# A change to a kernel

A Trainium2 kernel in Tile for eight cores. Each change is traced through the code before it is run; then its result is given, and at the end why.

## The inputs

From the reference program:

~~~python
kernel_name = 'mk_flamingo_gated_d1_seqx_r8_89dc6f'
~~~

The reference program's inputs, by name, type and shape, before any split over the cores:

~~~text
x: bfloat16 [8, 100, 256]
ctx_2048: bfloat16 [8, 1444, 256]
g_xattn: bfloat16 [1]
g_ffn: bfloat16 [1]
L0_xattn_Wq: bfloat16 [256, 2048]
L0_xattn_Wk: bfloat16 [256, 2048]
L0_xattn_Wv: bfloat16 [256, 2048]
L0_xattn_Wo: bfloat16 [2048, 256]
L0_ffn_gate_w: bfloat16 [64, 256]
L0_ffn_w_gate: bfloat16 [64, 176, 256]
L0_ffn_w_up: bfloat16 [64, 176, 256]
L0_ffn_w_down: bfloat16 [64, 256, 176]
L0_ffn_sh_gate: bfloat16 [352, 256]
L0_ffn_sh_up: bfloat16 [352, 256]
L0_ffn_sh_down: bfloat16 [256, 352]
~~~

## The kernel

This version passes the check below.

~~~python
import math
import concourse.bass as bass
import concourse.tile as tile
from concourse import mybir
from concourse.masks import make_identity
F32 = mybir.dt.float32
BF16 = mybir.dt.bfloat16
ACT = mybir.ActivationFunctionType
ALU = mybir.AluOpType
AX = mybir.AxisListType
CORES = ("core_a", "core_b", "hbm")
S, D, NK, H, HD = 100, 256, 1444, 16, 128
E, F, EL, FS = 64, 176, 8, 352
CAP = 150
KT = 12
KLAST = NK - 11 * 128
GH = 4
GN = GH * S
FT = EL * F // 128
HI = 1e18
LN_HI = math.log(HI)
SPLIT = ((0, 64), (64, 36))
def input_shard_spec():
    return {
        "x": (CORES, None, None),
        "ctx_2048": (CORES, None, None),
        "L0_ffn_w_gate": (CORES, None, None),
        "L0_ffn_w_up": (CORES, None, None),
        "L0_ffn_w_down": (CORES, None, None),
    }
def kernel(tc, ins, outs):
    nc = tc.nc
    out = outs[0]
    with (
        tc.sbuf_pool(name="big", bufs=1) as big,
        tc.sbuf_pool(name="work", bufs=2) as work,
        tc.psum_pool(name="ps_s", bufs=4) as ps_s,
        tc.psum_pool(name="ps_o", bufs=1) as ps_o,
        tc.psum_pool(name="ps_m", bufs=2) as ps_m,
    ):
        x_sb = big.tile([S, D], BF16, name="x_sb")
        ctx = big.tile([128, KT, D], BF16, name="ctx")
        ctx_d = ins["ctx_2048"][0]
        wq = [big.tile([128, 2, 512], BF16, name=f"wq{g}") for g in range(4)]
        wk0 = big.tile([128, 2, 512], BF16, name="wk0")
        wkT = [big.tile([128, GH, D], BF16, name=f"wkT{i}") for i in range(4)]
        wv = big.tile([128, 2, H * HD], BF16, name="wv")
        wo = big.tile([128, H, D], BF16, name="wo")
        wq_d = ins["L0_xattn_Wq"][:, :].rearrange("(k p) n -> p k n", p=128)
        wk_d = ins["L0_xattn_Wk"][:, :].rearrange("(k p) n -> p k n", p=128)
        wv_d = ins["L0_xattn_Wv"][:, :].rearrange("(k p) n -> p k n", p=128)
        wo_d = ins["L0_xattn_Wo"][:, :].rearrange("(h p) n -> p h n", p=128)
        def cols(g):
            return slice(g * 512, (g + 1) * 512)
        def ctx_load(eng, a, b):
            eng.dma_start(ctx[:, a:b, :], ctx_d[a * 128 : b * 128, :].rearrange("(k p) d -> p k d", p=128))
        ones = big.tile([128, 512], BF16, name="ones")
        nc.vector.memset(ones[:, 0:128], 1.0)
        nc.vector.memset(ones[:, 128:512], 1.0)
        nc.vector.memset(ctx[32:64, 11, :], 0.0)
        nc.vector.memset(ctx[64:128, 11, :], 0.0)
        nc.sync.dma_start(x_sb[:], ins["x"][0])
        nc.scalar.dma_start(wk0[:], wk_d[:, :, cols(0)])
        nc.sync.dma_start(wq[0][:], wq_d[:, :, cols(0)])
        ctx_load(nc.scalar, 0, 4)
        nc.scalar.preload_act_table_set("natural_log_exp_and_others")
        ctx_load(nc.sync, 4, 8)
        ctx_load(nc.sync, 8, 11)
        nc.sync.dma_start(ctx[0:KLAST, 11, :], ctx_d[11 * 128 : NK, :])
        for g in range(1, 4):
            nc.sync.dma_start_transpose(wkT[g][:], ins["L0_xattn_Wk"][:, cols(g)])
            nc.sync.dma_start(wq[g][:], wq_d[:, :, cols(g)])
            if g == 1:
                gsc = big.tile([128, 2], BF16, name="gsc")
                nc.sync.dma_start(gsc[:, 0:1], ins["g_xattn"][:].unsqueeze(0).to_broadcast([128, 1]))
                nc.sync.dma_start(gsc[:, 1:2], ins["g_ffn"][:].unsqueeze(0).to_broadcast([128, 1]))
                nc.sync.dma_start(wv[:, :, 0:1024], wv_d[:, :, 0:1024])
                nc.sync.dma_start(wo[:, 0:8, :], wo_d[:, 0:8, :])
        nc.sync.dma_start(wv[:, :, 1024:2048], wv_d[:, :, 1024:2048])
        nc.sync.dma_start(wo[:, 8:16, :], wo_d[:, 8:16, :])
        wgT = big.tile([128, 2, EL * F], BF16, name="wgT")
        wuT = big.tile([128, 2, EL * F], BF16, name="wuT")
        wd = big.tile([128, 2, EL * F], BF16, name="wd")
        shgT = big.tile([128, 2, FS], BF16, name="shgT")
        shuT = big.tile([128, 2, FS], BF16, name="shuT")
        shd = big.tile([128, 2, FS], BF16, name="shd")
        gwb = big.tile([128, 2, E], BF16, name="gwb")
        for m in range(2):
            nc.sync.dma_start(
                wd[:, m, :].rearrange("p (e f) -> p e f", e=EL),
                ins["L0_ffn_w_down"][:, m * 128 : (m + 1) * 128, :].rearrange("e p f -> p e f"),
            )
        nc.sync.dma_start(shd[:], ins["L0_ffn_sh_down"][:, :].rearrange("(k p) f -> p k f", p=128))
        nc.sync.dma_start_transpose(gwb[:], ins["L0_ffn_gate_w"][:, :])
        for t, nm in ((wgT, "L0_ffn_w_gate"), (wuT, "L0_ffn_w_up")):
            nc.sync.dma_start_transpose(t[:], ins[nm][:, :, :].rearrange("e f d -> (e f) d"))
        for t, nm in ((shgT, "L0_ffn_sh_gate"), (shuT, "L0_ffn_sh_up")):
            nc.sync.dma_start_transpose(t[:], ins[nm][:, :])
        eps = big.tile([S, 1], F32, name="eps")
        nc.gpsimd.memset(eps[:], 1e-5)
        mhalf = big.tile([S, 1], F32, name="mhalf")
        nc.gpsimd.memset(mhalf[:], -0.5)
        idf = big.tile([128, 128], F32, name="idf")
        idb = big.tile([128, 128], BF16, name="idb")
        make_identity(nc, idb[:])
        nc.gpsimd.tensor_copy(idf[:], idb[:])
        onef = big.tile([128, 1], F32, name="onef")
        nc.vector.memset(onef[:], 1.0)
        pre = big.tile([1, 1], F32, name="pre")
        ctxT = big.tile([128, 2, KT * 128], BF16, name="ctxT")
        qkT = big.tile([128, 2, H * S], BF16, name="qkT")
        wdT = big.tile([128, FT, D], BF16, name="wdT")
        shdT = big.tile([128, 3, D], BF16, name="shdT")
        gwT = big.tile([128, 2, E], F32, name="gwT")
        xT_k = [big.tile([128, 8, SPLIT[0][1]], BF16, name=f"xT_k{k}") for k in range(2)]
        xT_1 = big.tile([128, 8, 2, SPLIT[1][1]], BF16, name="xT_1")
        w_all = big.tile([E, 2 * S], BF16, name="w_all")
        y_all = [big.tile([128, 8, 2 * n], BF16, name=f"y_all{i}") for i, (_, n) in enumerate(SPLIT)]
        fin_all = big.tile([S, 8, D], BF16, name="fin_all")
        xT_own = big.tile([128, 2, S], BF16, name="xT_own")
        wT_own = big.tile([E, 2 * S], BF16, name="wT_own")
        y_own = [big.tile([128, 8, 2 * n], BF16, name=f"y_own{i}") for i, (_, n) in enumerate(SPLIT)]
        fin_own = big.tile([S, D], BF16, name="fin_own")
        x1 = big.tile([S, D], F32, name="x1")
        cnt = big.tile([1, 4], F32, name="cnt")
        wba = [big.tile([128, 8 * n], BF16, name=f"wba{i}") for i, (_, n) in enumerate(SPLIT)]
        pbuf = [big.tile([128, KT, GN], BF16, name=f"pbuf{i}") for i in range(2)]
        def norm_scale(src, t0=0, n=S):
            st = work.tile([S, 6], F32, name="bnst")
            mv = work.tile([S, 2], F32, name="bnmv")
            rs = work.tile([S, 1], F32, name="bnrs")
            ts_ = slice(t0, t0 + n)
            nc.vector.bn_stats(st[ts_, :], src[ts_, :])
            nc.vector.bn_aggr(mv[ts_, :], st[ts_, :])
            nc.scalar.activation(rs[ts_, :], mv[ts_, 1:2], ACT.Ln, bias=eps[ts_, :])
            nc.scalar.activation(rs[ts_, :], rs[ts_, :], ACT.Exp, scale=-0.5)
            return mv, rs
        def norm_scale_slow(src, t0, n):
            st = work.tile([S, 6], F32, name="bnst")
            mv = work.tile([S, 2], F32, name="bnmv")
            rs = work.tile([S, 1], F32, name="bnrs")
            ts_ = slice(t0, t0 + n)
            nc.vector.bn_stats(st[ts_, :], src[ts_, :])
            nc.vector.bn_aggr(mv[ts_, :], st[ts_, :])
            nc.vector.tensor_scalar(rs[ts_, :], mv[ts_, 1:2], 1e-5, None, ALU.add)
            nc.gpsimd.tensor_tensor(rs[ts_, :], rs[ts_, :], mhalf[ts_, :], ALU.pow)
            return mv, rs
        def norm_apply(src, dst, sc, t0=0, n=S, step=D):
            mv, rs = sc
            ts_ = slice(t0, t0 + n)
            for a in range(0, D, step):
                nc.vector.tensor_scalar(
                    dst[ts_, a : a + step], src[ts_, a : a + step], mv[ts_, 0:1], rs[ts_, :], ALU.subtract, ALU.mult
                )
        def mtile(shape, dt, name):
            return ps_m.tile(shape, dt, name=name, tag="m")
        def otile(i):
            return lambda shape, dt, name: ps_o.tile(shape, dt, name=name, tag=f"ot{i}")
        def stile(shape, dt, name):
            return ps_s.tile(shape, dt, name=name, tag="s")
        cc_cm = tc.collective(
            replica_groups=[list(range(8))],
            shared_outs=[xT_k[0][:], xT_k[1][:], xT_1[:], w_all[:], y_all[0][:], y_all[1][:], fin_all[:]],
            sems=8,
        )
        cpv, cps = nc.vector.tensor_copy, nc.scalar.copy
        ORDER = {mybir.EngineType.PE, mybir.EngineType.Activation, mybir.EngineType.DVE}
        with cc_cm as cc:
            xn = big.tile([S, D], BF16, name="xn")
            norm_apply(x_sb, xn, norm_scale(x_sb))
            for p in pbuf:
                nc.gpsimd.memset(p[32:64, 11, :], 0.0)
                nc.gpsimd.memset(p[64:128, 11, :], 0.0)
            emat = big.tile([E, 8, 128], BF16, name="emat")
            nc.gpsimd.memset(emat[:], 1.0)
            nc.gpsimd.affine_select(
                out=emat[:], in_=emat[:], pattern=[[128, 8], [1, 128]], compare_op=ALU.is_ge, fill=0.0, base=0,
                channel_multiplier=-16,
            )
            nc.gpsimd.affine_select(
                out=emat[:], in_=emat[:], pattern=[[-128, 8], [-1, 128]], compare_op=ALU.is_ge, fill=0.0, base=15,
                channel_multiplier=16,
            )
            before = big.tile([E, E], BF16, name="before")
            nc.gpsimd.memset(before[:], 0.0)
            for r in range(1, 8):
                nc.gpsimd.tensor_add(before[:, 8 * r : E], before[:, 8 * r : E], idb[0:E, 0 : E - 8 * r])
            tri = big.tile([S, S], BF16, name="tri")
            nc.gpsimd.memset(tri[:], 1.0)
            nc.gpsimd.affine_select(
                out=tri[:], in_=tri[:], pattern=[[1, S]], compare_op=ALU.is_ge, fill=0.0, base=0,
                channel_multiplier=-1,
            )
            tg = big.tile([128, 2], F32, name="tg")
            xnT = big.tile([128, 2, S], BF16, name="xnT")
            qT = [None] * 4
            def tanh_g():
                e = big.tile([128, 2], F32, name="tge")
                d = big.tile([128, 2], F32, name="tgd")
                nc.vector.tensor_scalar(e[:], gsc[:], -2.0, None, ALU.mult)
                nc.vector.scalar_tensor_tensor(e[:], gsc[:], 2.0, e[:], ALU.mult, ALU.min)
                nc.scalar.activation(e[:], e[:], ACT.Exp)
                nc.vector.tensor_scalar(d[:], e[:], 1.0, None, ALU.add)
                nc.vector.reciprocal(d[:], d[:])
                nc.vector.tensor_scalar(e[:], e[:], -1.0, 1.0, ALU.mult, ALU.add)
                nc.vector.tensor_mul(d[:], d[:], e[:])
                nc.vector.tensor_scalar(e[:], gsc[:], 0.0, None, ALU.is_ge)
                nc.vector.tensor_scalar(e[:], e[:], 2.0, -1.0, ALU.mult, ALU.add)
                nc.vector.tensor_mul(tg[:], d[:], e[:])
            def warm(n):
                pt = stile([128, 512], F32, "pwarm")
                for i in range(n):
                    nc.tensor.matmul(pt[:, 0:128], ones[:, 0:128], ones[:, 0:128], start=True, stop=True)
            def xn_tr():
                pt = stile([128, 2, 128], BF16, "ptx")
                for k in range(2):
                    nc.tensor.transpose(pt[:, k, 0:S], xn[:, k * 128 : (k + 1) * 128], idb[0:S, 0:S])
                cpv(xnT[:], pt[:, :, 0:S])
            def prep_w(g, cp=cpv, mid=None):
                step = 2 if g == 0 else GH
                for j0 in range(0, GH, step):
                    pw = (stile if g == 0 else mtile)([128, 8, 128], BF16, "pw")
                    for j in range(j0, j0 + step):
                        for k in range(2):
                            nc.tensor.transpose(pw[:, j * 2 + k, :], wk0[:, k, j * HD : (j + 1) * HD], idb[:])
                    cp(
                        wkT[g][:, j0 : j0 + step, :],
                        pw[:, 2 * j0 : 2 * (j0 + step), :].rearrange("p (j k) d -> p j (k d)", k=2),
                    )
                    if mid and j0 == 0:
                        mid()
            def prep_q(g):
                qT[g] = work.tile([128, GN], BF16, name="qT")
                step = 2 if g == 0 else GH
                for j0 in range(0, GH, step):
                    pq = (stile if g == 0 else mtile)([128, GN], F32, "pq")
                    for j in range(j0, j0 + step):
                        for k in range(2):
                            nc.tensor.matmul(
                                pq[:, j * S : (j + 1) * S], wq[g][:, k, j * HD : (j + 1) * HD], xnT[:, k, :],
                                start=(k == 0), stop=(k == 1),
                            )
                    c = slice(j0 * S, (j0 + step) * S)
                    (cpv if j0 == 0 else cps)(qT[g][:, c], pq[:, c])
            def prep_k(g, k, cp=cpv):
                pk = mtile([128, GN], F32, "pk")
                for j in range(GH):
                    w = wkT[g][:, j, :]
                    nc.tensor.matmul(
                        pk[:, j * S : (j + 1) * S], w[:, k * 128 : (k + 1) * 128],
                        qT[g][:, j * S : (j + 1) * S], start=True, stop=True,
                    )
                cp(qkT[:, k, g * GN : (g + 1) * GN], pk[:])
            def ctx_tr(k0, n, cp):
                pt = stile([128, 2, n * 128], BF16, "ptc")
                for j in range(n):
                    for k in range(2):
                        nc.tensor.transpose(
                            pt[:, k, j * 128 : (j + 1) * 128], ctx[:, k0 + j, k * 128 : (k + 1) * 128], idb[:]
                        )
                cp(ctxT[:, :, k0 * 128 : (k0 + n) * 128], pt[:])
            def score(g, kt):
                sc = stile([128, 512], F32, "sc")
                r = 128 if kt < 11 else KLAST
                for k in range(2):
                    nc.tensor.matmul(
                        sc[:, 0:GN], ctxT[:, k, kt * 128 : (kt + 1) * 128],
                        qkT[:, k, g * GN : (g + 1) * GN], start=(k == 0), stop=(k == 1),
                    )
                return nc.scalar.activation(pbuf[g % 2][0:r, kt, :], sc[0:r, 0:GN], ACT.Exp, scale=HD**-0.5)
            ots = {}
            def pv(g, kt):
                if kt == 0:
                    ots[g] = [ps_o.tile([128, 512], F32, name=f"ot{m}") for m in range(2)]
                for m in range(2):
                    nc.tensor.matmul(
                        ots[g][m][:, 0:GN], ctx[:, kt, m * 128 : (m + 1) * 128], pbuf[g % 2][:, kt, :],
                        start=(kt == 0), stop=(kt == KT - 1),
                    )
            s6s, rls, lnls, oTs, uTs = {}, {}, {}, {}, {}
            def den_sum(g):
                p = pbuf[g % 2]
                s6 = work.tile([128, 6, GN], BF16, name="s6", bufs=1)
                nc.vector.tensor_add(s6[:], p[:, 0:6, :], p[:, 6:12, :])
                nc.vector.tensor_add(s6[:, 0:3, :], s6[:, 0:3, :], s6[:, 3:6, :])
                nc.vector.tensor_add(s6[:, 3, :], s6[:, 0, :], s6[:, 1, :])
                nc.vector.tensor_add(s6[:, 4, :], s6[:, 2, :], s6[:, 3, :])
                s6s[g] = s6
            def den_early(g, i):
                p = pbuf[g % 2]
                add = nc.vector.tensor_add
                if i == 2:
                    s6 = s6s[g] = work.tile([128, 4, GN], BF16, name="s6e", bufs=1)
                    add(s6[:, 0:3, :], p[:, 0:3, :], p[:, 3:6, :])
                s6 = s6s[g]
                if i == 3:
                    add(s6[:, 0:2, :], s6[:, 0:2, :], p[:, 6:8, :])
                    add(s6[:, 0, :], s6[:, 0, :], s6[:, 1, :])
                if i == 4:
                    add(s6[:, 3, :], p[:, 8, :], p[:, 9, :])
                    add(s6[:, 2, :], s6[:, 2, :], s6[:, 3, :])
                    add(s6[:, 0, :], s6[:, 0, :], s6[:, 2, :])
                if i == 6:
                    add(s6[:, 3, :], p[:, 10, :], p[:, 11, :])
                    add(s6[:, 1, :], s6[:, 0, :], s6[:, 3, :])
            def den(g):
                pr = mtile([128, GN], F32, "pr")
                nc.tensor.matmul(pr[:], ones[:, 0:128], s6s[g][:, 4 if g < 3 else 1, :], start=True, stop=True)
                lnl = work.tile([128, GN], F32, name="lnl")
                nc.scalar.activation(lnl[:], pr[:], ACT.Ln)
                rls[g] = work.tile([128, GN], F32, name="rl")
                nc.scalar.activation(rls[g][:], lnl[:], ACT.Exp, scale=-1.0)
                lnls[g] = lnl
            def check(g):
                lnl = lnls[g]
                okt = work.tile([1, GN], BF16, name="okt", bufs=1)
                nc.vector.tensor_scalar(okt[:], rls[g][0:1, :], HI, None, ALU.is_le)
                nc.vector.scalar_tensor_tensor(
                    okt[:], lnl[0:1, :], LN_HI, okt[:], ALU.is_le, ALU.mult, accum_out=cnt[:, g : g + 1]
                )
            def evict_o(g):
                oTs[g] = [work.tile([128, GN], BF16, name=f"oT{m}") for m in range(2)]
                cpv(oTs[g][0][:], ots[g][0][:, 0:GN])
                cps(oTs[g][1][:], ots[g][1][:, 0:GN])
            def u_mm(g):
                uTs[g] = work.tile([128, GN], BF16, name="uT")
                pu = mtile([128, GN], F32, "pu")
                for j in range(GH):
                    h = g * GH + j
                    for m in range(2):
                        nc.tensor.matmul(
                            pu[:, j * S : (j + 1) * S], wv[:, m, h * HD : (h + 1) * HD],
                            oTs[g][m][:, j * S : (j + 1) * S], start=(m == 0), stop=(m == 1),
                        )
                nc.vector.tensor_mul(uTs[g][:], pu[:], rls[g][:])
            pxs = {}
            def px_mm(g):
                pxs[g] = mtile([S, D], F32, "px")
                for j in range(GH):
                    nc.tensor.matmul(
                        pxs[g][:], uTs[g][:, j * S : (j + 1) * S], wo[:, g * GH + j, :],
                        start=(j == 0), stop=(j == GH - 1),
                    )
            def px_add(g):
                nc.vector.scalar_tensor_tensor(
                    x1[:], pxs[g][:], tg[0:S, 0:1], x_sb[:] if g == 0 else x1[:], ALU.mult, ALU.add
                )
            def heads(ap):
                return ap.rearrange("p (j t) -> p j t", j=GH)
            def part(hf):
                t0, n = SPLIT[hf]
                return t0, n, slice(t0, t0 + n), slice(0, GH * n)
            def pv_p(hf, kt):
                t0, n, ts_, c = part(hf)
                if kt == 0:
                    if hf == 0:
                        ots[3, 0] = [ps_o.tile([128, 512], F32, name=f"ot{m}") for m in range(2)]
                    else:
                        ots[3, 1] = [stile([128, 512], F32, f"otp{m}") for m in range(2)]
                for m in range(2):
                    nc.tensor.matmul(
                        heads(ots[3, hf][m][:, c]), ctx[:, kt, m * 128 : (m + 1) * 128],
                        heads(pbuf[1][:, kt, :])[:, :, ts_], start=(kt == 0), stop=(kt == KT - 1),
                    )
            def evict_p(hf):
                t0, n, ts_, c = part(hf)
                oTs[3, hf] = [work.tile([128, GN], BF16, name=f"oT{m}") for m in range(2)]
                cpv(oTs[3, hf][0][:, c], ots[3, hf][0][:, c])
                cps(oTs[3, hf][1][:, c], ots[3, hf][1][:, c])
            def u_p(hf):
                t0, n, ts_, c = part(hf)
                uTs[3, hf] = work.tile([128, GN], BF16, name="uT")
                pu = mtile([128, GN], F32, "pu")
                for j in range(GH):
                    h = 3 * GH + j
                    for m in range(2):
                        nc.tensor.matmul(
                            pu[:, j * n : (j + 1) * n], wv[:, m, h * HD : (h + 1) * HD],
                            oTs[3, hf][m][:, j * n : (j + 1) * n], start=(m == 0), stop=(m == 1),
                        )
                nc.vector.tensor_mul(heads(uTs[3, hf][:, c]), heads(pu[:, c]), heads(rls[3][:])[:, :, ts_])
            def px_p(hf):
                t0, n, ts_, c = part(hf)
                pxs[3, hf] = stile([S, D], F32, "pxp")
                for j in range(GH):
                    nc.tensor.matmul(
                        pxs[3, hf][ts_, :], uTs[3, hf][:, j * n : (j + 1) * n], wo[:, 3 * GH + j, :],
                        start=(j == 0), stop=(j == GH - 1),
                    )
            def px_add_p(hf):
                t0, n, ts_, c = part(hf)
                nc.vector.scalar_tensor_tensor(
                    x1[ts_, :], pxs[3, hf][ts_, :], tg[ts_, 0:1], x1[ts_, :], ALU.mult, ALU.add
                )
            def tr_d(t0, cp, mk=stile):
                n = min(4, FT - t0)
                pt = mk([128, 4, 2, 128], BF16, "ptd")
                for j in range(n):
                    for k in range(2):
                        nc.tensor.transpose(
                            pt[:, j, k, :], wd[:, k, :].rearrange("p (c t) -> p c t", t=FT)[:, :, t0 + j], idb[:]
                        )
                def ev(cp):
                    cp(wdT[:, t0 : t0 + n, :], pt[:, 0:n, :, :].rearrange("p j k d -> p j (k d)"))
                if cp is None:
                    return ev
                ev(cp)
            def tr_shd():
                pt = mtile([128, 3, 256], BF16, "pts2")
                for j in range(3):
                    r = 128 if j < 2 else 96
                    for k in range(2):
                        nc.tensor.transpose(
                            pt[0:r, j, k * 128 : (k + 1) * 128], shd[:, k, j * 128 : j * 128 + r], idb[:]
                        )
                def ev(cp):
                    cp(shdT[:, 0:2, :], pt[:, 0:2, :])
                    cp(shdT[0:96, 2, :], pt[0:96, 2, :])
                return ev
            with tc.manual_schedule(engines=ORDER):
                warm(26)
                prep_w(0, cps, xn_tr)
                prep_q(0)
                ctx_tr(0, 2, cpv)
                prep_k(0, 0, cps)
                prep_k(0, 1)
                ctx_tr(2, 2, cps)
                ctx_tr(4, 4, cpv)
                for kt in range(4):
                    score(0, kt)
                score(0, 4)
                score(0, 5)
                ctx_tr(8, 4, cpv)
                prep_q(1)
                score(0, 6)
                score(0, 7)
                prep_k(1, 0)
                score(0, 8)
                score(0, 9)
                prep_k(1, 1)
                score(0, 10)
                score(0, 11)
                tanh_g()
                for g in range(3):
                    for i in range(6):
                        score(g + 1, 2 * i)
                        score(g + 1, 2 * i + 1)
                        if i == 0 and g > 0:
                            u_mm(g - 1)
                        pv(g, 2 * i)
                        pv(g, 2 * i + 1)
                        if i == 0:
                            den_sum(g)
                        if g == 2 and 2 <= i <= 4:
                            den_early(3, i)
                        if i == 1 and g > 0:
                            px_mm(g - 1)
                            px_add(g - 1)
                        if i == 2 and g < 2:
                            prep_q(g + 2)
                        if i == 3 and g < 2:
                            prep_k(g + 2, 0)
                        if i == 4 and g < 2:
                            prep_k(g + 2, 1)
                        if i == 3:
                            den(g)
                            if g < 2:
                                check(g)
                    evict_o(g)
                tr_d(0, cps)
                den_early(3, 6)
                check(2)
                for kt in range(3):
                    pv_p(0, kt)
                den(3)
                lc = mtile([S, 16], F32, "lc")
                for j in range(GH):
                    nc.tensor.matmul(
                        lc[:, j : j + 1], s6s[3][:, 1, j * S : (j + 1) * S], ones[:, 0:1], start=True, stop=True
                    )
                ok = work.tile([S, 6], F32, name="ok", bufs=1)
                nc.vector.tensor_scalar(ok[:, 0:GH], lc[:, 0:GH], 1.0 / HI, None, ALU.is_ge)
                nc.vector.scalar_tensor_tensor(
                    ok[:, 0:GH], lc[:, 0:GH], HI, ok[:, 0:GH], ALU.is_le, ALU.mult, accum_out=ok[:, 5:6]
                )
                nc.scalar.mul(gwT[:], gwb[:], 0.5)
                for kt in range(3, 6):
                    pv_p(0, kt)
                u_mm(2)
                pf = mtile([1, 4], F32, "pf")
                nc.tensor.matmul(pf[:, 0:1], ok[:, 5:6], onef[0:S, :], start=True, stop=True)
                nc.vector.tensor_copy(cnt[:, 3:4], pf[:, 0:1])
                tot = work.tile([1, 1], F32, name="tot")
                nc.vector.reduce_sum(tot[:], cnt[:], axis=AX.X)
                flag = work.tile([1, 1], mybir.dt.int32, name="flag")
                nc.vector.tensor_scalar(flag[:], tot[:], -1.0, float(S * H), ALU.mult, ALU.add)
                for kt in range(6, KT):
                    pv_p(0, kt)
                evict_p(0)
                for kt in range(3):
                    pv_p(1, kt)
                fv = nc.values_load(flag[:], min_val=0, max_val=S * H)
                u_p(0)
                px_mm(2)
                px_add(2)
                px_p(0)
                with tc.If(fv > 0):
                    cpv(x1[:], x_sb[:])
                    with tc.For_i(0, H, 1) as h:
                        srow = work.tile([S, 3, 482], F32, name="srow", bufs=1)
                        prow = work.tile([S, NK], BF16, name="prow", bufs=1)
                        mx = work.tile([S, 4], F32, name="mx")
                        for c in range(3):
                            w = 482 if c < 2 else NK - 964
                            sc = ps_o.tile([128, 512], F32, name="scx", tag="ot0")
                            for k in range(2):
                                nc.tensor.matmul(
                                    sc[0:S, 0:w], qkT[:, k, bass.ds(h * S, S)],
                                    ctxT[:, k, c * 482 : c * 482 + w], start=(k == 0), stop=(k == 1),
                                )
                            cpv(srow[:, c, 0:w], sc[0:S, 0:w])
                        sflat = srow[:].rearrange("p c n -> p (c n)")[:, 0:NK]
                        nc.vector.reduce_max(mx[:, 0:1], sflat, axis=AX.X)
                        nc.vector.tensor_scalar(mx[:, 1:2], mx[:, 0:1], -(HD**-0.5), None, ALU.mult)
                        nc.scalar.activation(
                            prow[:], sflat, ACT.Exp, scale=HD**-0.5, bias=mx[:, 1:2], accum_out=mx[:, 2:3]
                        )
                        nc.vector.reciprocal(mx[:, 3:4], mx[:, 2:3])
                        px_ = pbuf[0]
                        for k0 in range(0, KT, 6):
                            pt = ps_o.tile([128, 8, 128], BF16, name="ptp", tag="ot1")
                            for kt in range(k0, k0 + 6):
                                r = 128 if kt < 11 else KLAST
                                nc.tensor.transpose(
                                    pt[0:r, kt - k0, 0:S], prow[:, kt * 128 : kt * 128 + r], idb[0:S, 0:S]
                                )
                            n = 6 if k0 == 0 else 5
                            cpv(px_[:, k0 : k0 + n, 0:S], pt[:, 0:n, 0:S])
                            if n == 5:
                                cpv(px_[0:KLAST, 11, 0:S], pt[0:KLAST, 5, 0:S])
                        oT = work.tile([128, 2, S], BF16, name="oTx", bufs=1)
                        for m in range(2):
                            po = mtile([128, S], F32, "pox")
                            for kt in range(KT):
                                r = 128 if kt < 11 else KLAST
                                nc.tensor.matmul(
                                    po[:], ctx[0:r, kt, m * 128 : (m + 1) * 128], px_[0:r, kt, 0:S],
                                    start=(kt == 0), stop=(kt == KT - 1),
                                )
                            cpv(oT[:, m, :], po[:])
                        pu = mtile([128, S], F32, "pux")
                        for m in range(2):
                            nc.tensor.matmul(
                                pu[:], wv[:, m, bass.ds(h * HD, HD)], oT[:, m, :], start=(m == 0), stop=(m == 1)
                            )
                        uT = work.tile([128, S], BF16, name="uTx", bufs=1)
                        cpv(uT[:], pu[:])
                        px = mtile([S, D], F32, "pxz")
                        nc.tensor.matmul(px[:], uT[:], wo[:, bass.ds(h, 1), :], start=True, stop=True)
                        dx = work.tile([S, D], F32, name="dxx", bufs=1)
                        nc.vector.tensor_scalar(dx[:], px[:], mx[:, 3:4], tg[0:S, 0:1], ALU.mult, ALU.mult)
                        nc.vector.tensor_add(x1[:], x1[:], dx[:])
                    nc.vector.memset(pxs[3, 0][:], 0.0)
                    for m in range(2):
                        nc.vector.memset(ots[3, 1][m][:], 0.0)
                    nc.vector.memset(pbuf[1][:], 0.0)
                    nc.vector.memset(rls[3][:], 0.0)
                xn2 = big.tile([S, D], F32, name="xn2")
                xnf = big.tile([128, 2, S], F32, name="xnf")
                px_add_p(0)
                for kt in range(3, KT):
                    pv_p(1, kt)
                sc0 = norm_scale(x1, *SPLIT[0])
                evict_p(1)
                nc.scalar.activation(pre[:], onef[0:1, :], ACT.Silu)
                norm_apply(x1, xn2, sc0, *SPLIT[0], 128)
                tr_d(4, cps, otile(0))
                u_p(1)
                pt = [stile([128, 128], F32, f"ptx{k}") for k in range(2)]
                n = SPLIT[0][1]
                for k in range(2):
                    nc.tensor.transpose(pt[k][:, 0:n], xn2[0:n, k * 128 : (k + 1) * 128], idf[0:n, 0:n])
                    cpv(xT_own[:, k, 0:n], pt[k][:, 0:n])
                    cc.remote_dma_broadcast_einops(
                        xT_k[k][:], xT_own[:, k, 0:n], remote_sem=cc.sems[7 if k == 0 else 0],
                        repeat="R p t -> S p R t",
                    )
                ev_wd8 = tr_d(8, None, otile(1))
                px_p(1)
                px_add_p(1)
                sc1 = norm_scale_slow(x1, *SPLIT[1])
                ev_shd = tr_shd()
                def second_tokens():
                    pt = [otile(k)([128, 128], F32, f"pty{k}") for k in range(2)]
                    n = SPLIT[1][0]
                    for k in range(2):
                        nc.tensor.transpose(pt[k][:, 0:S], xn2[:, k * 128 : (k + 1) * 128], idf[0:S, 0:S])
                    for k in range(2):
                        cps(xnf[:, k, :], pt[k][:, 0:S])
                        cpv(xT_own[:, k, n:S], pt[k][:, n:S])
                    cc.remote_dma_broadcast_einops(
                        xT_1[:], xT_own[:, :, n:S], remote_sem=cc.sems[6], repeat="R p k t -> S p R k t"
                    )
                msk = big.tile([S, E], BF16, name="msk")
                wgt = big.tile([S, E], F32, name="wgt")
                plg = mtile([S, E], F32, "plg")
                def logits():
                    for k in range(2):
                        nc.tensor.matmul(plg[:], xnf[:, k, :], gwT[:, k, :], start=(k == 0), stop=(k == 1))
                def route():
                    lg = big.tile([S, E], F32, name="lg")
                    cpv(lg[:], plg[:])
                    top = big.tile([S, 8], F32, name="top")
                    ex = big.tile([S, E], F32, name="ex")
                    zs = big.tile([S, 1], F32, name="zs")
                    th = big.tile([S, E], F32, name="th")
                    nc.vector.max(top[:], lg[:])
                    nc.scalar.activation(th[:], lg[:], ACT.Tanh, bias=top[:, 0:1], scale=-1.0)
                    yield
                    rest = big.tile([S, E], F32, name="rest")
                    nc.vector.memset(top[:, 6:8], 3.0e38)
                    nc.vector.match_replace(rest[:], top[:], lg[:], -3.0e38)
                    nc.vector.tensor_scalar(ex[:], th[:], 1.0, None, ALU.add)
                    nc.vector.tensor_tensor(msk[:], rest[:], lg[:], ALU.not_equal)
                    nc.vector.reciprocal(ex[:], ex[:])
                    nc.vector.scalar_tensor_tensor(
                        ex[:], th[:], 1.0, ex[:], ALU.subtract, ALU.mult, accum_out=zs[:]
                    )
                    em = big.tile([S, E], F32, name="em")
                    ts = big.tile([S, 1], F32, name="ts")
                    nc.vector.scalar_tensor_tensor(em[:], ex[:], 1.0, msk[:], ALU.mult, ALU.mult, accum_out=ts[:])
                    yield
                    den = big.tile([S, 1], F32, name="den")
                    nc.vector.scalar_tensor_tensor(den[:], zs[:], 1e-20, ts[:], ALU.mult, ALU.add)
                    rden = big.tile([S, 1], F32, name="rden")
                    nc.vector.reciprocal(rden[:], den[:])
                    nc.vector.tensor_scalar(wgt[:], em[:], rden[:], tg[0:S, 1:2], ALU.mult, ALU.mult)
                    yield
                def route_send():
                    pwt = mtile([E, 256], F32, "pwt")
                    nc.tensor.transpose(pwt[:, 0:S], wgt[:], idf[0:S, 0:S])
                    nc.tensor.matmul(pwt[:, 128 : 128 + S], msk[:], tri[:], start=True, stop=True)
                    cpv(
                        wT_own[:].rearrange("e (i t) -> e i t", i=2),
                        pwt[:].rearrange("e (i t) -> e i t", i=2)[:, :, 0:S],
                    )
                    cc.remote_dma_broadcast_einops(
                        w_all[:], wT_own[:], remote_sem=cc.sems[1], rearrange="R (S e) t -> S (R e) t"
                    )
                hsh = big.tile([128, 3, S], BF16, name="hsh")
                psh = []
                def pgu(j):
                    o = 0 if j < 2 else 2
                    return psh[j // 2][:, (j - o) * 2 * S : (j - o + 1) * 2 * S].rearrange("p (i t) -> p i t", i=2)
                def shared_mm(j):
                    if not psh:
                        psh.extend(ps_o.tile([128, 512], F32, name=f"psh{i}", tag=f"ot{i}") for i in range(2))
                    r = 128 if j < 2 else 96
                    for i, wt in enumerate((shgT, shuT)):
                        for k in range(2):
                            nc.tensor.matmul(
                                pgu(j)[0:r, i, :], wt[:, k, j * 128 : j * 128 + r], xT_own[:, k, :],
                                start=(k == 0), stop=(k == 1),
                            )
                def shared_ev(j):
                    r = 128 if j < 2 else 96
                    sg = work.tile([128, S], BF16, name="sgs")
                    nc.scalar.activation(sg[0:r, :], pgu(j)[0:r, 0, :], ACT.Silu)
                    nc.vector.tensor_mul(hsh[0:r, j, :], pgu(j)[0:r, 1, :], sg[0:r, :])
                z = big.tile([S, D], F32, name="z")
                def shared_down():
                    pz = mtile([S, D], F32, "pz")
                    for j in range(3):
                        r = 128 if j < 2 else 96
                        nc.tensor.matmul(pz[:], hsh[0:r, j, :], shdT[0:r, j, :], start=(j == 0), stop=(j == 2))
                    nc.vector.scalar_tensor_tensor(z[:], pz[:], tg[0:S, 1:2], x1[:], ALU.mult, ALU.add)
                cc.wait_inc(cc.sems[7], 16, acquire=[xT_k[0][:]])
                cc.wait_inc(cc.sems[0], 16, acquire=[xT_k[1][:]])
                thr = big.tile([E, 1], F32, name="thr")
                wkeep = big.tile([E, S], BF16, name="wkeep")
                def xv(hf, k):
                    return xT_k[k][:] if hf == 0 else xT_1[:, :, k, :]
                def v(ap):
                    return ap.rearrange("p (r t) -> p r t", r=8)
                h0a = [big.tile([128, FT, 8 * SPLIT[0][1]], BF16, name="h0a")]
                h1s, yps = {}, {}
                gu, banks = {}, []
                def gate_up_mm(hf, ft, mid=None):
                    t0, n = SPLIT[hf]
                    N = 8 * n
                    if not banks:
                        banks.extend(stile([128, 512], F32, f"gu{i}") for i in range(4))
                    pg_, pu_ = banks[ft % 2], banks[2 + ft % 2]
                    pair = ((pg_, wgT), (pu_, wuT)) if hf == 0 else ((pu_, wuT), (pg_, wgT))
                    order = [(d, k) for d in pair for k in range(2)]
                    if hf == 0 and ft == 0:
                        order.sort(key=lambda dk: dk[1])
                    for i, ((dst, wt), k) in enumerate(order):
                        if i == 2 and mid:
                            mid()
                        nc.tensor.matmul(
                            v(dst[:, 0:N]), wt[:, k, :].rearrange("p (c t) -> p c t", t=FT)[:, :, ft], xv(hf, k),
                            start=(k == 0), stop=(k == 1),
                        )
                    gu[hf, ft] = (pg_, pu_)
                def gate_up_ev(hf, ft):
                    N = 8 * SPLIT[hf][1]
                    pg_, pu_ = gu.pop((hf, ft))
                    sg = work.tile([128, 512], BF16, name="sg", bufs=3)
                    if hf == 1:
                        uw = work.tile([128, 512], BF16, name="uw")
                        nc.vector.tensor_mul(uw[:, 0:N], pu_[:, 0:N], wba[hf][:])
                        nc.scalar.activation(sg[:, 0:N], pg_[:, 0:N], ACT.Silu)
                        h1s[hf, ft] = work.tile([128, 512], BF16, name="h1", bufs=6)
                        nc.vector.tensor_mul(h1s[hf, ft][:, 0:N], uw[:, 0:N], sg[:, 0:N])
                        return
                    nc.scalar.activation(sg[:, 0:N], pg_[:, 0:N], ACT.Silu)
                    up = pu_
                    if 4 <= ft <= 7:
                        up = work.tile([128, 512], BF16, name="uw")
                        nc.scalar.copy(up[:, 0:N], pu_[:, 0:N])
                    return lambda: nc.vector.tensor_mul(h0a[hf][:, ft, :], up[:, 0:N], sg[:, 0:N])
                def weights():
                    cc.wait_inc(cc.sems[1], 16, acquire=[w_all[:]])
                    pc = mtile([E, 4], F32, "pc")
                    nc.tensor.matmul(pc[:, 0:1], before[:], w_all[:, 2 * S - 1 : 2 * S], start=True, stop=True)
                    nc.vector.tensor_scalar(thr[:], pc[:, 0:1], -1.0, float(CAP), ALU.mult, ALU.add)
                    nc.vector.scalar_tensor_tensor(
                        wkeep[:], w_all[:, S : 2 * S], thr[:], w_all[:, 0:S], ALU.is_le, ALU.mult
                    )
                def weights_spread(hf):
                    t0, n = SPLIT[hf]
                    pb = mtile([128, 512], F32, "pb")
                    for r in range(8):
                        nc.tensor.matmul(
                            pb[:, r * n : (r + 1) * n], emat[:, r, :], wkeep[:, t0 : t0 + n], start=True, stop=True
                        )
                    cps(wba[hf][:], pb[:, 0 : 8 * n])
                def weigh(hf, ft):
                    N = 8 * SPLIT[hf][1]
                    h1s[hf, ft] = work.tile([128, 512], BF16, name="h1", bufs=6)
                    nc.vector.tensor_mul(h1s[hf, ft][:, 0:N], h0a[hf][:, ft, :], wba[hf][:])
                def down(hf, ft):
                    N = 8 * SPLIT[hf][1]
                    if ft == 0:
                        yps[hf] = [ps_o.tile([128, 512], F32, name=f"yps{m}", tag=f"ot{m}") for m in range(2)]
                    for m in range(2):
                        nc.tensor.matmul(
                            yps[hf][m][:, 0:N], wdT[:, ft, m * 128 : (m + 1) * 128], h1s[hf, ft][:, 0:N],
                            start=(ft == 0), stop=(ft == FT - 1),
                        )
                def y_send(hf):
                    N = 8 * SPLIT[hf][1]
                    yo = y_own[hf][:].rearrange("p r (m t) -> p r m t", m=2)
                    cpv(yo[:, :, 0, :], v(yps[hf][0][:, 0:N]))
                    cps(yo[:, :, 1, :], v(yps[hf][1][:, 0:N]))
                    cc.remote_dma_broadcast_einops(
                        y_all[hf][:], y_own[hf][:], remote_sem=cc.sems[2 + hf], rearrange="R p S f -> S p R f"
                    )
                def sum_y(hf):
                    n = SPLIT[hf][1]
                    cc.wait_inc(cc.sems[2 + hf], 16, acquire=[y_all[hf][:]])
                    t4 = big.tile([128, 4, 2 * n], F32, name="t4")
                    nc.gpsimd.tensor_tensor(t4[:], y_all[hf][:, 0:4, :], y_all[hf][:, 4:8, :], ALU.add)
                    nc.gpsimd.tensor_tensor(t4[:, 0:2, :], t4[:, 0:2, :], t4[:, 2:4, :], ALU.add)
                    nc.gpsimd.tensor_tensor(t4[:, 0, :], t4[:, 0, :], t4[:, 1, :], ALU.add)
                    return t4
                def acc_y(hf, t4=None):
                    t0, n = SPLIT[hf]
                    ts_ = slice(t0, t0 + n)
                    ms = [slice(m * 128, (m + 1) * 128) for m in range(2)]
                    acc = [mtile([S, 128], F32, f"acc{m}") for m in range(2)]
                    if t4 is not None:
                        for m in range(2):
                            nc.tensor.transpose(acc[m][ts_, :], t4[:, 0, m * n : (m + 1) * n], idf[:])
                            nc.vector.tensor_add(fin_own[ts_, ms[m]], acc[m][ts_, :], z[ts_, ms[m]])
                    else:
                        for m in range(2):
                            nc.tensor.matmul(acc[m][ts_, :], idf[0:S, ts_], z[:, ms[m]], start=True, stop=False)
                        cc.wait_inc(cc.sems[2 + hf], 16, acquire=[y_all[hf][:]])
                        y3 = big.tile([128, 3, 2 * n], BF16, name="y3")
                        nc.vector.tensor_add(y3[:], y_all[hf][:, 2:5, :], y_all[hf][:, 5:8, :])
                        for src, k in ((y_all[hf], 2), (y3, 3)):
                            for m in range(2):
                                for r in range(k):
                                    nc.tensor.matmul(
                                        acc[m][ts_, :], src[:, r, m * n : (m + 1) * n], idb[:],
                                        start=False, stop=(k == 3 and r == 2),
                                    )
                        cpv(fin_own[ts_, ms[0]], acc[0][ts_, :])
                        cps(fin_own[ts_, ms[1]], acc[1][ts_, :])
                    cc.remote_dma_broadcast_einops(
                        fin_all[t0 : t0 + n, :, :], fin_own[t0 : t0 + n, :], remote_sem=cc.sems[4 + hf],
                        repeat="R p f -> S p R f",
                    )
                    cc.wait_inc(cc.sems[4 + hf], 16, acquire=[fin_all[t0 : t0 + n, :, :]])
                    nc.sync.dma_start(
                        out[:, t0 : t0 + n, :].rearrange("r p f -> p r f"), fin_all[t0 : t0 + n, :, :]
                    )
                steps = route()
                mids = {3: logits}
                for ft in range(FT):
                    gate_up_mm(0, ft, mids.get(ft))
                    if ft == 6:
                        shared_mm(0)
                        shared_mm(1)
                        route_send()
                        shared_mm(2)
                    mul = gate_up_ev(0, ft)
                    if ft == 8:
                        weights()
                    if ft == 9:
                        weights_spread(0)
                    if ft == 0:
                        ev_wd8(cps)
                        mul()
                        norm_apply(x1, xn2, sc1, *SPLIT[1], 128)
                        continue
                    if ft == 2:
                        second_tokens()
                    if 3 <= ft <= 5:
                        next(steps)
                    if ft == 4:
                        ev_shd(cps)
                        cc.wait_inc(cc.sems[6], 16, acquire=[xT_1[:]])
                    if ft < 10:
                        mul()
                    if 7 <= ft <= 8:
                        shared_ev(ft - 7)
                    if ft == 8:
                        shared_ev(2)
                for ft in range(4):
                    weigh(0, ft)
                mul()
                for ft in range(FT):
                    if ft + 4 < FT:
                        weigh(0, ft + 4)
                    down(0, ft)
                    if ft == 3:
                        shared_down()
                    if ft == 6:
                        weights_spread(1)
                y_send(0)
                t4 = sum_y(0)
                for ft in range(FT + 3):
                    if ft < FT:
                        gate_up_mm(1, ft)
                        gate_up_ev(1, ft)
                    if ft >= 3:
                        down(1, ft - 3)
                    if ft == 7:
                        acc_y(0, t4)
                y_send(1)
                acc_y(1)
~~~

## The check

Each version is built for the chip and then run in the instruction-level simulator with its race detector on. The run must end, and the outputs must be finite and agree with the reference within bounds. A version can fail by a data race, a semaphore race, a deadlock, NaN or inf, wrong values, a read of memory that it has not written, or a refusal by the build. The simulator fills memory that was never written with NaN and refuses most reads of bytes that still belong to an earlier tile. Tile gives a tile its slot at its first write; tiles of one tag take their slots in the order in which the code first writes them, while other ready work may be reordered; a deadlock over slots is found when the kernel is built.

## Change 1, to the kernel above

~~~diff
--- before.py
+++ after.py
@@ -83,19 +83,20 @@
         wd = big.tile([128, 2, EL * F], BF16, name="wd")
         shgT = big.tile([128, 2, FS], BF16, name="shgT")
         shuT = big.tile([128, 2, FS], BF16, name="shuT")
-        shd = big.tile([128, 2, FS], BF16, name="shd")
+        shdT = big.tile([128, 3, D], BF16, name="shdT")
         gwb = big.tile([128, 2, E], BF16, name="gwb")
         for m in range(2):
             nc.sync.dma_start(
                 wd[:, m, :].rearrange("p (e f) -> p e f", e=EL),
                 ins["L0_ffn_w_down"][:, m * 128 : (m + 1) * 128, :].rearrange("e p f -> p e f"),
             )
-        nc.sync.dma_start(shd[:], ins["L0_ffn_sh_down"][:, :].rearrange("(k p) f -> p k f", p=128))
         nc.sync.dma_start_transpose(gwb[:], ins["L0_ffn_gate_w"][:, :])
         for t, nm in ((wgT, "L0_ffn_w_gate"), (wuT, "L0_ffn_w_up")):
             nc.sync.dma_start_transpose(t[:], ins[nm][:, :, :].rearrange("e f d -> (e f) d"))
         for t, nm in ((shgT, "L0_ffn_sh_gate"), (shuT, "L0_ffn_sh_up")):
             nc.sync.dma_start_transpose(t[:], ins[nm][:, :])
+        nc.sync.dma_start_transpose(shdT[:, 0:2, :], ins["L0_ffn_sh_down"][:, 0:256])
+        nc.sync.dma_start_transpose(shdT[0:96, 2, :], ins["L0_ffn_sh_down"][:, 256:FS])
         eps = big.tile([S, 1], F32, name="eps")
         nc.gpsimd.memset(eps[:], 1e-5)
         mhalf = big.tile([S, 1], F32, name="mhalf")
@@ -110,7 +111,6 @@
         ctxT = big.tile([128, 2, KT * 128], BF16, name="ctxT")
         qkT = big.tile([128, 2, H * S], BF16, name="qkT")
         wdT = big.tile([128, FT, D], BF16, name="wdT")
-        shdT = big.tile([128, 3, D], BF16, name="shdT")
         gwT = big.tile([128, 2, E], F32, name="gwT")
         xT_k = [big.tile([128, 8, SPLIT[0][1]], BF16, name=f"xT_k{k}") for k in range(2)]
         xT_1 = big.tile([128, 8, 2, SPLIT[1][1]], BF16, name="xT_1")
@@ -392,10 +392,13 @@
                 nc.vector.scalar_tensor_tensor(
                     x1[ts_, :], pxs[3, hf][ts_, :], tg[ts_, 0:1], x1[ts_, :], ALU.mult, ALU.add
                 )
-            def tr_d(t0, cp, mk=stile):
+            ptds = {}
+            def tr_d(t0, cp, mk=stile, part=range(4)):
                 n = min(4, FT - t0)
-                pt = mk([128, 4, 2, 128], BF16, "ptd")
-                for j in range(n):
+                if part[0] == 0:
+                    ptds[t0] = mk([128, 4, 2, 128], BF16, "ptd")
+                pt = ptds[t0]
+                for j in range(part[0], min(n, part[-1] + 1)):
                     for k in range(2):
                         nc.tensor.transpose(
                             pt[:, j, k, :], wd[:, k, :].rearrange("p (c t) -> p c t", t=FT)[:, :, t0 + j], idb[:]
@@ -405,18 +408,6 @@
                 if cp is None:
                     return ev
                 ev(cp)
-            def tr_shd():
-                pt = mtile([128, 3, 256], BF16, "pts2")
-                for j in range(3):
-                    r = 128 if j < 2 else 96
-                    for k in range(2):
-                        nc.tensor.transpose(
-                            pt[0:r, j, k * 128 : (k + 1) * 128], shd[:, k, j * 128 : j * 128 + r], idb[:]
-                        )
-                def ev(cp):
-                    cp(shdT[:, 0:2, :], pt[:, 0:2, :])
-                    cp(shdT[0:96, 2, :], pt[0:96, 2, :])
-                return ev
             with tc.manual_schedule(engines=ORDER):
                 warm(26)
                 prep_w(0, cps, xn_tr)
@@ -503,7 +494,9 @@
                 u_p(0)
                 px_mm(2)
                 px_add(2)
+                tr_d(4, None, otile(0), range(0, 2))
                 px_p(0)
+                tr_d(4, None, otile(0), range(2, 4))(cps)
                 with tc.If(fv > 0):
                     cpv(x1[:], x_sb[:])
                     with tc.For_i(0, H, 1) as h:
@@ -574,7 +567,7 @@
                 evict_p(1)
                 nc.scalar.activation(pre[:], onef[0:1, :], ACT.Silu)
                 norm_apply(x1, xn2, sc0, *SPLIT[0], 128)
-                tr_d(4, cps, otile(0))
+                ev_wd8 = tr_d(8, None, otile(1))
                 u_p(1)
                 pt = [stile([128, 128], F32, f"ptx{k}") for k in range(2)]
                 n = SPLIT[0][1]
@@ -585,11 +578,9 @@
                         xT_k[k][:], xT_own[:, k, 0:n], remote_sem=cc.sems[7 if k == 0 else 0],
                         repeat="R p t -> S p R t",
                     )
-                ev_wd8 = tr_d(8, None, otile(1))
                 px_p(1)
                 px_add_p(1)
                 sc1 = norm_scale_slow(x1, *SPLIT[1])
-                ev_shd = tr_shd()
                 def second_tokens():
                     pt = [otile(k)([128, 128], F32, f"pty{k}") for k in range(2)]
                     n = SPLIT[1][0]
@@ -821,7 +812,6 @@
                     if 3 <= ft <= 5:
                         next(steps)
                     if ft == 4:
-                        ev_shd(cps)
                         cc.wait_inc(cc.sems[6], 16, acquire=[xT_1[:]])
                     if ft < 10:
                         mul()
~~~

### Trace

1. The diff, in order.
 - Loads: `shd` (128×2×352 bf16) goes. `shdT` is declared earlier. Its plain load goes, and two `dma_start_transpose` calls are appended to the sync queue, into `shdT[:, 0:2, :]` and `shdT[0:96, 2, :]`.
 - The later `shdT` declaration goes.
 - `tr_d` gains `part=range(4)` and the dictionary `ptds`, so one PSUM tile can be filled in two calls.
 - `tr_shd` goes, with its `m`-tag tile `pts2`.
 - `tr_d(4, ...)` in tag `ot0` moves before `tc.If`, split around `px_p(0)`.
 - `tr_d(8, ...)` in tag `ot1` moves to before `u_p(1)`.
 - `ev_shd = tr_shd()` and `ev_shd(cps)` go.

2. Shapes of the first new transpose. The removed load read `L0_ffn_sh_down` with `"(k p) f -> p k f"`, p=128, into [128,2,352], so the tensor is [256, 352]. Columns 0:256 give a [256, 256] source. The destination `shdT[:, 0:2, :]` is [128, 2, 256]. `wkT[g]` takes [256, 512] into [128, 4, 256], so column c lands at partition c%128, block c//128. The result is shdT[p, j, d] = sh_down[d, j*128+p]. The removed code wrote `pt[0:r, j, k*128:(k+1)*128]` from `shd[:, k, j*128:...]`, which is the same layout. Values agree.

3. The second new transpose. The source is columns 256:352, [256, 96]; the destination is [96, 256] on partitions 0 to 95. Dtype is 2 bytes and 96 is a multiple of 16. The byte offset in the partition is 2*256*2 = 1024, a multiple of 32 past the tile base. Is a 96-wide source legal? Every earlier transpose has a source row of 256 or 512 elements. The Trainium skill's DMA page says that a DRAM input with fewer than 128 in the free dim is smaller than one xbar tile, and that software can fall back to a rearranged pattern, inefficient but working. The builder's handling is not printed. If it falls back, 96×256 = 24,576 two-byte elements go over 96 partitions; k=16, so about 1,536 per engine, far below 65,535. This is the one operand whose acceptance the printed lines do not settle; nothing shown forbids it.

4. Does anything read shdT bytes that no one writes? `shared_down` takes `hsh[0:r, j, :]` and `shdT[0:r, j, :]` with r = 128, 128, 96. Blocks 0 and 1 come whole from the first DMA, block 2 rows 0 to 95 from the second. Rows 96 to 127 of block 2 are never read. The wait formerly made through `shd`, the PE and `ev_shd(cps)` becomes the tracked dependency of the matmul on the DMA write to a pool tile.

5. Two transposing streams? Both new calls are on `nc.sync`, as is every other transpose in the kernel, so they share a stream. Transposes beside remote sends are a hazard, but remote sends from this core are serialized against its transposes by the framework, and the first send, `xT_k[0]`, is late. It can only be delayed. Remote receives beside a core's transposes were a question already with `shuT` last in the queue; the change adds no remote send.

6. `tr_d` by hand, FT = 8*176/128 = 11.
 - `tr_d(0, cps)`: n=4, part[0]=0, new tile from `stile`, j in 0..3, evicted to wdT[0:4].
 - `tr_d(4, None, otile(0), range(0, 2))`: n=4, new tile, j in range(0, min(4,2)) = 0,1; its returned `ev` is dropped.
 - `tr_d(4, None, otile(0), range(2, 4))`: part[0]=2, `pt = ptds[4]`, j in range(2, min(4,4)) = 2,3; the returned `ev` is called with `cps`, writing wdT[4:8] after all eight transposes.
 - `tr_d(8, None, otile(1))`: n=3, j in 0..2; `ev` reads `pt[:, 0:3]` only.
 The parameter `part` hides the function `part(hf)` only inside `tr_d`, which does not call it. All eleven blocks of wdT are written.

7. Slot `ot0` (bufs=1), 4*2*128*2 = 2048 bytes, one bank. Before it: `ots[3, 0][0]`, filled by `pv_p(0, 0..11)` and read by `cpv` in `evict_p(0)`. That eviction stands before `u_p(0)`, hence before the first moved transpose, so the PE waits on a DVE instruction that precedes in order. Next tenant: `scx` inside the If, or `pty0`. Could the If hold `scx` behind an unreleased `ptd`? The last reader is `(cps)` on the line before `tc.If(fv > 0)`, so the release stands outside and ahead of it.

8. Does splitting the fill hurt the bank? `px_p(0)` writes an `s`-tag tile, another bank. A bf16 PE transpose clears bank bits but never accumulates, and `ot0` has no open group: `pv_p(0, ·)` stopped at kt=11. Each output is 128 elements at unit step, so pairs are aligned words. The ACT read waits for the PE writes under bank tracking.

9. Slot `ot1`. `ots[3, 0][1]` is read by `cps` in `evict_p(0)`; `ptp` lives inside the If. Then the moved `tr_d(8)` fills it, and `ev_wd8(cps)` drains it at `ft == 0`. The next tenant is `pty1` in `second_tokens`, at `ft == 2`. Between the new place and ft 0, `u_p(1)` uses `m`, and `ptx0/1`, `pxp` and `gu0..3` use `s`. No instruction wants `ot1` early, so no ring forms.

10. `m` slots without `pts2`. The order is now `pu`(u_p(1)), `plg`, `pwt`, `pc`, `pb`, and so on, in two slots. `plg` is first written in `logits` at ft 3 and read by `cpv(lg[:], plg[:])` the same trip; `pwt` follows at ft 6. One fewer long-lived tile only loosens the pool.

11. Is wd ready for the moved reads, and does wdT keep an earlier reader? `tr_d(0, cps)` already reads `wd` earlier, and its two DMAs write all of it. `down` is the first reader of wdT, well after. On the slow path the loop never touches wdT or `ptd`, so running the eviction before the If leaves it intact. SBUF shrinks by 2*352*2 = 1408 bytes per partition.

12. Weighing. Slot order, PSUM use, coverage and values all close. The riskiest new access is the [256, 96] transpose into `shdT[0:96, 2, :]`, for which a refusal at build is the likeliest failure; the stated fallback for sub-tile DRAM inputs and the `r = 96` read bound support it. The forecast is a pass, with a build refusal as the residual risk.

Verdict before the run: it passes the check (chance of passing: 73 in 100).

### Result

The version passed the check.

## Why change 1 passed

A near version deadlocked:

~~~text
concourse.bass_interp.DeadlockException: Deadlock detected!
Tile scx_927 (needed by I-910, BassTileConditionalBlock from kernel.py::500) is waiting for a slot of tag 'ot0' of pool 'ps_o' (bufs=1); all of that tag's slots are held by ptd_896.
If the tiles on a line above must be live at the same time, raise bufs= for their tag or give some of them another tag.
Core 0, ins I-1006, InstTensorScalarPtr from kernel.py::392 deadlocked waiting for instruction I-998, InstTensorTensor from kernel.py::555 to complete in instruction I-1006
[cut]
~~~

From that version to this one:

~~~diff
--- before.py
+++ after.py
@@ -497,5 +497,5 @@
                 tr_d(4, None, otile(0), range(0, 2))
                 px_p(0)
-                ev_wd4 = tr_d(4, None, otile(0), range(2, 4))
+                tr_d(4, None, otile(0), range(2, 4))(cps)
                 with tc.If(fv > 0):
                     cpv(x1[:], x_sb[:])
@@ -568,5 +568,4 @@
                 nc.scalar.activation(pre[:], onef[0:1, :], ACT.Silu)
                 norm_apply(x1, xn2, sc0, *SPLIT[0], 128)
-                ev_wd4(cps)
                 ev_wd8 = tr_d(8, None, otile(1))
                 u_p(1)
~~~

The place most likely to break is tag `ot0` of `ps_o`, which has `bufs=1`. The change moves `tr_d(4, ...)` in `otile(0)` ahead of `with tc.If(fv > 0):`, and the If body first writes its own `ot0` tile, `scx`. The If block can start only when the one slot is free, so the last reader of `ptd` must stand before it.

`tr_d(4, None, otile(0), range(2, 4))(cps)` does that: it makes the last transposes and at once copies the tile to `wdT[4:8]`. The earlier `ots[3, 0][0]` is read in `evict_p(0)`, before both calls.

The near version kept only `ev_wd4` there and called `ev_wd4(cps)` after the If, behind `norm_apply(x1, xn2, sc0, ...)`. Its message names the pair: `scx_927`, needed by the conditional block, waits for `ot0`, held by `ptd_896`. The copy that frees `ptd` stood behind the block in the manual order. The last line shown before the cut (I-1006 on I-998) is likely `px_add_p(0)` after the If waiting for the `x1` add inside it, a consequence. The message shows that `ptd` still held the slot; that its last reader frees it is borne out by the diff, which moves only that eviction.

`ot1` is safe because its moved tile, `tr_d(8, ...)`, is filled after the If.

The trace in hindsight. The forecast was right. Step 7 decided it: it asked whether the If could hold `scx` behind an unreleased `ptd`, and closed that with the `(cps)` call before `tc.If`, the very line the near version lacked. Recounts hold: the `ptd` tile is 4*2*128*2 = 2048 bytes, one bank; 24,576/16 = 1,536; `shd` freed 2*352*2 = 1,408 bytes.

Step 3 left the [256, 96] transpose into `shdT[0:96, 2, :]` open, resting on builder handling that is not printed; the result settles that the build accepts it and the values agree. Step 12 ranked that transpose as the riskiest access; the near run shows the slot was the sharper risk. How remote receives beside a transpose behave on the chip, touched in step 5, is not run.

To carry over. When a PSUM tile of a `bufs=1` tag is moved ahead of a `tc.If` whose body writes that tag, check that its last reader also stands before the If; in a manual schedule a later eviction on a listed engine deadlocks the build.
